# A change to a kernel

A Trainium2 kernel in raw Bass. Each change is traced through the code before it is run; then its result is given, and at the end why.

## The inputs

From the reference program:

~~~python
kernel_name = 'mk_decoder_preln_d2_seqx_r4_838b66'
~~~

The reference program's inputs, by name, type and shape:

~~~text
x: float32 [16, 256, 256]
ctx_768: float32 [16, 120, 192]
L0_attn_in_proj_w: float32 [768, 256]
L0_attn_out_proj_w: float32 [256, 256]
L0_attn_ln_gamma: float32 [256]
L0_attn_ln_beta: float32 [256]
L0_xattn_wq: float32 [256, 256]
L0_xattn_bq: float32 [256]
L0_xattn_wk: float32 [256, 192]
L0_xattn_bk: float32 [256]
L0_xattn_wv: float32 [256, 192]
L0_xattn_bv: float32 [256]
L0_xattn_wo: float32 [256, 256]
L0_xattn_bo: float32 [256]
L0_ffn_kernel: float32 [256, 256]
L0_ffn_bias: float32 [256]
L0_ffn_a: float32 [256, 16]
L0_ffn_b: float32 [16, 256]
L1_attn_q_w: float32 [256, 256]
L1_attn_q_b: float32 [256]
L1_attn_k_w: float32 [256, 256]
L1_attn_k_b: float32 [256]
L1_attn_v_w: float32 [256, 256]
L1_attn_v_b: float32 [256]
L1_attn_o_w: float32 [256, 256]
L1_attn_o_b: float32 [256]
L1_attn_qn_scale: float32 [256]
L1_attn_kn_scale: float32 [256]
L1_xattn_Wq: float32 [256, 256]
L1_xattn_bq: float32 [256]
L1_xattn_Wk: float32 [192, 256]
L1_xattn_bk: float32 [256]
L1_xattn_Wv: float32 [192, 256]
L1_xattn_bv: float32 [256]
L1_ffn_expert_weights: float32 [64, 256, 256]
L1_ffn_hyperplanes: float32 [256, 6]
~~~

## The kernel

This version passes the check below. Parts that the changes do not touch are left out, as marked.

~~~python
from contextlib import ExitStack
import numpy as np
import concourse.bass as bass
from concourse import mybir
ALU = mybir.AluOpType
ACT = mybir.ActivationFunctionType
F32 = mybir.dt.float32
BF16 = mybir.dt.bfloat16
I32 = mybir.dt.int32
AX_X = mybir.AxisListType.X
P = 128
B = 16
S = 256
D = 256
H = 16
HD = D // H
TT = S // P
KT = D // P
SC = 120
C = 192
HH = P // HD
BF_PARTS = 3
PAIRS = [(0, 0), (0, 1), (1, 0), (0, 2), (2, 0), (1, 1)]
STACK = len(PAIRS) * HD
STACK_M = STACK + BF_PARTS
# ... lines 26 to 31 left out
SLOTS = 4
W_NAMES = ["in_q", "in_k", "in_v", "in_o", "x_q", "x_k", "x_v", "x_o", "l_q", "l_k", "l_v", "l_o"]
def rope_tables():
    inv = (1.0 / np.float32(10000.0) ** (np.arange(0, HD, 2, dtype=np.float32) / np.float32(HD))).astype(np.float32)
    freqs = np.arange(S, dtype=np.float32)[:, None] * inv[None, :]
    emb = np.concatenate([freqs, freqs], axis=-1)
    cos, sin = np.cos(emb).astype(np.float32), np.sin(emb).astype(np.float32)
    sin = sin * np.where(np.arange(HD) % 2 == 0, -1.0, 1.0).astype(np.float32)
    out = []
    for t in (cos, sin):
        t = t.reshape(TT, P, 1, HD, 1).transpose(1, 0, 2, 3, 4)
        out.append(np.ascontiguousarray(np.broadcast_to(t, (P, TT, KT, HD, HH)).reshape(P, TT * D)).astype(np.float32))
# ... lines 44 to 55 left out
def setup_stage(nc, t, d):
    with ExitStack() as ctx:
        stage_sems = ctx.enter_context(StageSemaphores(nc))
        sem = lambda name: stage_sems.new(name)
        sb = lambda name, shape, dt: ctx.enter_context(nc.sbuf_tensor(name, shape, dt))
# ... lines 61 to 69 left out
        lora_a = sb("lora_a", [P, 2, HD], F32)
        lora_b = sb("lora_b", [HD, D], F32)
        lora_aT = sb("lora_aT", [HD, KT, P], F32)
# ... lines 73 to 77 left out
        ps = [ctx.enter_context(nc.psum_tensor(f"setup_ps{i}", [P, 2, D], F32)) for i in range(4)]
# ... lines 79 to 102 left out
        block = ctx.enter_context(nc.Block())
        @block.sync
        def _(sp):
            for j, name in enumerate(W_NAMES):
                src = w_src[name]
                sp.dma_start(raw[:, j, :, 0:src.shape[1]], src.rearrange("(t p) f -> p t f", p=P)).then_inc(w_in, 16)
            for j, name in enumerate(("x_bv", "l_bq", "l_bk", "l_bv")):
                sp.dma_start(rows[0:1, j, :], d[name].rearrange("(a n) -> a n", a=1)).then_inc(small_in, 16)
            for name in ("x_bo", "l_bo", "ffn_bias"):
                sp.dma_start(rows3[name][0:1, :], d[name].rearrange("(a n) -> a n", a=1)).then_inc(small_in, 16)
            with nc.allow_non_contiguous_dma(reason="a vector of 256 spread over partitions"):
                for j, name in enumerate(("ln_gamma", "ln_beta", "qn", "kn")):
                    sp.dma_start(cols[:, j, :], d[name].rearrange("(t p) -> p t", p=P)).then_inc(small_in, 16)
                for name in ("x_bq", "x_bk"):
                    for m in range(KT):
                        sp.dma_start(t["col_" + name][:, m:m + 1],
                                      d[name].rearrange("(m h c) -> m c h", h=HH, c=HD)[m]).then_inc(small_in, 16)
                for name in ("c_bq", "c_bk"):
                    sp.dma_start(t["col_" + name][:, :], d[name].rearrange("(t p) -> p t", p=P)).then_inc(small_in, 16)
            sp.dma_start(ffn_w[:, :, :], d["ffn_w"].rearrange("(t p) f -> p t f", p=P)).then_inc(small_in, 16)
            sp.dma_start(lora_a[:, :, :], d["ffn_a"].rearrange("(t p) f -> p t f", p=P)).then_inc(small_in, 16)
            sp.dma_start(lora_b[:, :], d["ffn_b"]).then_inc(small_in, 16)
            sp.dma_start(t["hyper"][:, :, :], d["hyper"].rearrange("(t p) f -> p t f", p=P)).then_inc(small_in, 16)
            sp.dma_start(t["cos"][:, :], d["cos"]).then_inc(small_in, 16)
            sp.dma_start(t["sin"][:, :], d["sin"]).then_inc(small_in, 16)
            sp.wait_ge(x_in, 64)
            sp.wait_ge(small_in, 16 * 23)
# ... lines 130 to 144 left out
        def _(pool):
# ... lines 146 to 152 left out
            constants = [(k[STACK:STACK_M, :], 1.0) for k in t["kstack"]]
            for v in t["v"]:
                constants += [(v[:, :, :, HD + 1:32], 0.0), (v[:, :, :, HD:HD + 1], 1.0)]
# ... lines 156 to 162 left out
        def _(dve):
# ... lines 164 to 171 left out
            for j, name in enumerate(W_NAMES):
                if name[-1] in "qk":
                    dve.wait_ge(w_ps, j + 1)
                    for k, rows_k in enumerate((P, C - P if name == "x_k" else P)):
                        out = t["wT"][0:rows_k, j, k, :].rearrange("p (m c h) -> p m h c", m=KT, c=HD)
                        in_ = ps[j % 4][0:rows_k, k, :].rearrange("p (m h c) -> p m h c", m=KT, c=HD)
# ... lines 178 to 197 left out
            for j, col in ((0, 0), (1, 0), (2, 0), (8, 2), (9, 3)):
                for k in range(KT):
                    dve.tensor_scalar(t["wT"][:, j, k, :], t["wT"][:, j, k, :], cols[:, col, k:k + 1], None,
                                      ALU.mult).then_inc(scaled, 1)
            for j, name in enumerate(("bc_x_v", "bc_l_q", "bc_l_k", "bc_l_v", "bc_x_o", "bc_l_o", "bc_ffn")):
                dve.wait_ge(bcast_ps, j + 1)
                out, in_ = t[name][:, :], ps[j % 2][:, 0, :]
                if name in ("bc_l_q", "bc_l_k"):
                    out = out.rearrange("p (m c h) -> p m h c", m=KT, c=HD)
                    in_ = in_.rearrange("p (m h c) -> p m h c", m=KT, c=HD)
# ... lines 208 to 227 left out
            dve.tensor_copy(lora_aT[:, :, :], ps[2][0:HD, 0, :].rearrange("p (k c) -> p k c", k=KT)).then_inc(aT_ok, 1)
# ... lines 229 to 231 left out
        def _(pe):
# ... lines 233 to 250 left out
                        pe.matmul(ps[2][:, 0, j * KT + m:j * KT + m + 1], t["wT"][:, j, k, m * P:(m + 1) * P],
                                  cols[:, 1, k:k + 1], start=(k == 0), stop=(k == KT - 1))
            for k in range(KT):
                i = pe.matmul(ps[3][:, 0, :], beta_bc[:, k, :], t["wT"][:, 2, k, :], start=(k == 0), stop=(k == KT - 1))
            i.then_inc(bias_ps, 1)
            pe.wait_ge(small_in, 16 * 23)
            pe.wait_ge(ones_ok, 1)
            srcs = [rows[0:1, j, :] for j in range(4)] + [rows3[n][0:1, :] for n in ("x_bo", "l_bo", "ffn_bias")]
            for j, src in enumerate(srcs):
                if j >= 2:
                    pe.wait_ge(bcast_out, j - 1)
                pe.matmul(ps[j % 2][:, 0, :], ones[0:1, :], src, start=True, stop=True).then_inc(bcast_ps, 1)
            pe.wait_ge(bias_out, 1)
            for k in range(KT):
                i = pe.transpose(ps[2][0:HD, 0, k * P:(k + 1) * P], lora_a[:, k, :], ident[:, :])
            i.then_inc(aT_ps, 1)
            pe.wait_ge(aT_ok, 1)
            for k in range(KT):
                i = pe.matmul(ps[3][:, k, :], lora_aT[:, k, :], lora_b[:, :], start=True, stop=True)
            i.then_inc(ab_ps, 1)
KINDS = ("self", "cross", "sigmoid")
UNITS = len(KINDS) * B
FIRST, LAST = -4, UNITS + 1
FFN_LAG = 26
COPY_DMAS = len(PAIRS) * 16
ORDERS = {
    "self": """
        np sT0 s qa s qb p0q dq0 s sT1 s pv2 e0 pv3 o1 e1 s
        ka s kb p0k dk0 oT1 sT2 s e2 p1q dq1 p2q dq2 sT3 e3 nT p1k dk1 s p2k dk2 va rows vb s
        pv0 pv1 o0 s aT s sT4 e4 s z cl s sT5 e5 oT0 xb s
        sT6 e6 pa st fac cx pb s sT7 e7 s""",
    "cross": """
        np sT0 qa qb p0q dq0 sT1 s pv2 e0 pv3 o1 e1 s
        ka kb p0k dk0 oT1 s p1q dq1 nT p1k dk1 s va fr vb p2q dq2 p2k dk2 rows rope_q rope_k
        sT2 e2 aT s sT3 fxb fz pv0 pv1 cx s o0 e3 xb cl
        s pa z st fst fac ffac pb s qT oT0 fa fb kT""",
    "sigmoid": """
        sT0 qa qb rope_q sT1 p0q dq0 pv2 e0 pv3 o1 e1 ka kb rope_k
        sT2 p1q dq1 p0k dk0 fr oT1 e2 sT3 va vb rows p1k dk1 p2q dq2 e3
        pv0 pv1 o0 aT p2k dk2 sT4 fxb st fz e4 sT5 pa z pb e5 xb
        sT6 fst fac ffac qT e6 fa fb sT7 oT0 kT e7""",
}
LEAD = {"sT": 0, "e": 0, "pv": 0, "va": 1, "vb": 1, "nT": 1, "np": 1, "s": 2, "qa": 3, "qb": 3, "ka": 3, "kb": 3, "rope_q": 3,
        "rope_k": 3, "z": 4, "rows": 4, "xb": 4, "cx": 4, "cl": 5, "qT": 3, "kT": 3, "o1": -1, "oT1": -1, "aT": -1,
        "pa": -1, "pb": -1, "st": -2, "fac": -2, "o0": 0, "oT0": 0}
FFN = {"fr": 0, "fxb": 0, "fz": 0, "fa": 0, "fb": 0, "fst": -1, "ffac": -1}
def kind_of(u):
    return KINDS[u // B]
def chunks_of(u):
    return 4 if kind_of(u) == "cross" else 4 * TT
def maxima_of(u):
    return {"self": TT * H * S // 512, "cross": TT * H // 4, "sigmoid": 0}[kind_of(u)]
def split_unit(p):
    if p + 3 < 2 * B:
        return p + 3
    return p + 2 if p + 2 >= 2 * B else None
def jobs_of(p):
    kind = kind_of(min(max(p, 0), UNITS - 1))
    seen, out = {"s": 0}, []
    for word in ORDERS[kind].split():
        job, i = word, 0
        if word[0:2] in ("sT", "pv") or word in ("o0", "o1", "oT0", "oT1") or word[0] == "e":
            job, i = word[:-1], int(word[-1])
        if job in FFN:
            b = p - FFN_LAG + FFN[job]
# ... lines 316 to 323 left out
        lead = -1 if word in ("pv2", "pv3") else LEAD[word] if word in LEAD else LEAD[job]
# ... lines 325 to 334 left out
        if job in ("nT", "np") and its == "sigmoid":
            continue
        if job in ("cx", "cl") and its != "cross":
            continue
        if job in ("qT", "kT", "rope_q", "rope_k") and its != "sigmoid":
# ... lines 340 to 349 left out
def layers_stage(nc, t, d):
    ring = {}
    for p in PERIODS:
        for job, u, i in ORDER[p]:
            if job in ("s", "vb", "oT", "pb", "fb") or job in ("qb", "kb") and kind_of(u) == "sigmoid":
                ring[job, u, i] = len(ring)
    copied = {}
    for p in PERIODS:
        for job, u, i in ORDER[p]:
            if job in ("z", "fz", "cx", "nT", "aT", "qT", "kT") or job in ("qb", "kb") and kind_of(u) != "sigmoid":
                copied[job, u, i] = len(copied)
    chunk, pv, rows_no, stats_no, xb_no = (numbered(names) for names in (
        ("sT",), ("pv",), ("rows", "fr"), ("st", "fst"), ("xb", "fxb")))
    z_no = numbered(("z", "fz"))
    z_jobs = list(z_no)
    with ExitStack() as ctx:
        stage_sems = ctx.enter_context(StageSemaphores(nc))
        sem = lambda name: stage_sems.new("l_" + name)
        sb = lambda name, shape, dt: ctx.enter_context(nc.sbuf_tensor("l_" + name, shape, dt))
        st = sb("st", [P, TT, 6], F32)
        z = [sb(f"z{i}", [P, TT * D], F32) for i in range(2)]
        zT = [sb(f"zT{i}", [P, KT, S], F32) for i in range(3)]
        ffn_zT = sb("ffn_zT", [P, KT, S], F32)
        whole = {"q": sb("q", [P, KT * S], F32), "k": sb("k", [P, KT * S], F32)}
        parts = {w: [[sb(f"{w}part{p}{i}", [P, KT * S], BF16) for i in range(BF_PARTS)] for p in range(2)] for w in "qk"}
        probs = [sb(f"probs{i}", [P, 4 * S], F32) for i in range(4)]
        o_sb = [sb(f"o{i}", [P, 2, S], F32) for i in range(2)]
        dsum = sb("dsum", [P, TT, 8], F32)
        rden = [sb(f"rden{i}", [P, TT, 8], F32) for i in range(2)]
        attn = sb("attn", [P, TT, D], F32)
        attnT = sb("attnT", [P, KT, S], F32)
        cx = [sb(f"cx{i}", [SC, C], F32) for i in range(2)]
        cxT = [sb(f"cxT{i}", [P, 2, SC], F32) for i in range(3)]
        tok = {"q": sb("tokq", [P, TT * D], F32), "k": sb("tokk", [P, TT * D], F32)}
        tok_sin = sb("tok_sin", [P, TT * D], F32)
        nmax = [sb(f"nmax{i}", [P, TT, H], F32) for i in range(2)]
        nrest = sb("nrest", [P, TT, H], F32)
# ... lines 387 to 394 stand in the diff
        copy_full, copy_empty = sem("copy_full"), sem("copy_empty")
        sT_ps, p_ok = sem("sT_ps"), sem("p_ok")
        pv_ps, o_ok = sem("pv_ps"), sem("o_ok")
        rows_ok, xb_ok, stats_ok, factors_ok = sem("rows_ok"), sem("xb_ok"), sem("stats_ok"), sem("factors_ok")
        n_ok, n_dma = sem("n_ok"), sem("n_dma")
        cx_dma = [sem(f"cx_dma{i}") for i in range(2)]
        stack_dma = {w: [sem(f"{w}_dma{i}") for i in range(2)] for w in "qk"}
        first_ok = {w: {False: sem(w + "_first"), True: sem(w + "_first_sig")} for w in "qk"}
        rest_ok = {w: {False: sem(w + "_rest"), True: sem(w + "_rest_sig")} for w in "qk"}
        second_ok = {w: sem(w + "_second") for w in "qk"}
        third_ok = {w: {False: sem(w + "_third"), True: sem(w + "_third_sig")} for w in "qk"}
        tok_ok = {w: sem("tok_" + w) for w in "qk"}
        rot_ok = {w: sem("rot_" + w) for w in "qk"}
        dve_own, pool_own = sem("dve_own"), sem("pool_own")
        block = ctx.enter_context(nc.Block())
        def width(u):
            return SC if kind_of(u) == "cross" else S
        def sig(u):
            return kind_of(u) == "sigmoid"
        def nth(u):
            return u - 2 * B + 1 if sig(u) else u + 1
        def copies_of(u):
            return COPY_DMAS * (u // 2 + 1)
        def last_chunk(u):
            return chunk["sT", u, chunks_of(u) - 1]
# ... lines 420 to 429 left out
        chunk_list = list(chunk)
        def factors_after(which, b):
            return factor_counts[which, b]
        factor_counts = {}
        total = 0
        for p in PERIODS:
            if p in (-4, -3, -2):
                lo, hi = ((0, 2), (2, 6), (6, B))[p + 4]
                total += (hi - lo) * TT
                for b in range(lo, hi):
                    factor_counts["start", b] = total
            for job, u, i in ORDER[p]:
                if job == "fac":
                    total += TT
                    factor_counts[kind_of(u), u % B] = total
                elif job == "ffac":
                    total += TT
                    factor_counts["ffn", u] = total
        @block.sync
        def _(sp):
            def load_context(u):
                if u - 2 >= B:
                    sp.wait_ge(copy_full, copied["cx", u - 2, 0] + 1)
# ... lines 453 to 459 stand in the diff
                wd = S if w == "q" else width(u)
                for r, pair in enumerate(PAIRS):
                    if pair["qk".index(w)] == part:
                        dst = stack[r * HD:(r + 1) * HD, 0:H * wd].rearrange("c (h x) -> c h x", h=HH)
                        sp.dma_start(dst, parts[w][u % 2][part][:, 0:KT * wd]).then_inc(stack_dma[w][u % 2], 16)
            for p in PERIODS:
                for job, u, i in ORDER[p]:
                    if job == "cl":
                        load_context(u)
                    elif job[0] == "d":
                        stack_rows(job[1], int(job[2]), u)
        def first_part(eng, w, u):
            wd = KT * (S if w == "q" else width(u))
            eng.wait_ge(copy_empty, copied[(w + "T" if sig(u) else w + "b"), u, 0] + 1)
            if u >= 2:
                eng.wait_ge(stack_dma[w][u % 2], copies_of(u - 2))
            src, first = whole[w][:, 0:wd], parts[w][u % 2][0][:, 0:wd]
            eng.tensor_copy(first, src).then_inc(first_ok[w][sig(u)], 1)
            eng.wait_ge(first_ok[w][sig(u)], nth(u))
            eng.tensor_tensor(src, src, first, ALU.subtract).then_inc(rest_ok[w][sig(u)], 1)
        def third_part(eng, w, u):
            wd = KT * (S if w == "q" else width(u))
            eng.wait_ge(second_ok[w], u + 1)
            p3 = parts[w][u % 2]
            eng.tensor_tensor(p3[2][:, 0:wd], whole[w][:, 0:wd], p3[1][:, 0:wd], ALU.subtract).then_inc(third_ok[w][sig(u)], 1)
        @block.gpsimd
        def _(pool):
# ... lines 487 to 491 left out
            def factors(lo, hi, second_eps):
                f = t["factors"][:, :, lo:hi]
                var = t["mv"][:, 2 * lo:2 * hi].rearrange("p (c two) -> p c two", two=2)[:, :, 1]
                half = t["minus_half"][:, lo:hi]
                link(pool.tensor_scalar(f[:, 3], var, EPS_LN, None, ALU.add))
                i = pool.tensor_tensor(f[:, 0], f[:, 3], half, ALU.pow)
                if second_eps is not None:
# ... lines 499 to 502 left out
                    link(pool.tensor_tensor(f[:, 1], f[:, 3], half, ALU.pow))
# ... lines 504 to 519 left out
            def maximum_parts(u):
                pool.wait_ge(ring_empty, ring["s", u, maxima_of(u) - 1] + 1)
# ... lines 522 to 528 left out
            def rotate(w, u):
                n = u - 2 * B + 1
                pool.wait_ge(tok_ok[w], n)
                pair = lambda a: a[:, :].rearrange("p (x two h) -> p x two h", two=2, h=HH)
# ... lines 533 to 535 left out
                pool.tensor_tensor(tok[w][:, :], tok[w][:, :], tok_sin[:, :], ALU.add).then_inc(rot_ok[w], 1)
                pool.wait_ge(rot_ok[w], n)
            for p in PERIODS:
                if p in (-4, -3, -2):
                    lo, hi = ((0, 2), (2, 6), (6, B))[p + 4]
                    factors(lo * TT, hi * TT, EPS_LN)
                for job, u, i in ORDER[p]:
                    if job == "np":
                        maximum_parts(u)
                    elif job == "fac":
                        after_unit(u)
                    elif job == "ffac":
                        after_linear(u)
                    elif job in ("p0q", "p0k") and not sig(u):
                        first_part(pool, job[2], u)
                    elif job in ("p2q", "p2k") and not sig(u):
                        third_part(pool, job[2], u)
                    elif job == "xb":
                        add_bias(job, u, t["bc_l_o" if sig(u) else "bc_x_o"])
                    elif job == "fxb":
                        add_bias(job, u, t["bc_ffn"])
                    elif job in ("rope_q", "rope_k"):
                        rotate(job[-1], u)
        @block.scalar
# ... lines 560 to 571 stand in the diff
                copy_out("z", u)
                act.activation(zT[u % 3][:, :, :].rearrange("p k s -> p (k s)"), copy_bank[:, :], ACT.Identity).then_inc(copy_empty, 1)
            def transposed_linear_rows(b):
                copy_out("fz", b)
                act.activation(ffn_zT[:, :, :].rearrange("p k s -> p (k s)"), copy_bank[:, :], ACT.Identity).then_inc(copy_empty, 1)
            def transposed_context(u):
                copy_out("cx", u)
                act.activation(cxT[u % 3][:, 0, :], copy_bank[:, 0:SC], ACT.Identity)
                act.activation(cxT[u % 3][0:C - P, 1, :], copy_bank[0:C - P, SC:2 * SC], ACT.Identity).then_inc(copy_empty, 1)
            def projected(w, u):
                copy_out(w + "b", u)
                if u > 0:
                    act.wait_ge(third_ok[w][False], nth(u - 1))
                wd = S if w == "q" else width(u)
                col = t[("col_x_b" if kind_of(u) == "cross" else "col_in_") + w]
                for j in range(KT):
                    i = act.activation(whole[w][:, j * wd:(j + 1) * wd], copy_bank[:, j * wd:(j + 1) * wd], ACT.Identity,
                                       bias=col[:, j:j + 1])
                i.then_inc(copy_empty, 1)
            def rotated(w, u):
                copy_out(w + "T", u)
                act.wait_ge(third_ok[w][sig(u - 1)], nth(u - 1))
                act.activation(whole[w][:, :], copy_bank[:, :], ACT.Identity).then_inc(copy_empty, 1)
            def second_part(w, u):
                act.wait_ge(rest_ok[w][sig(u)], nth(u))
                wd = KT * (S if w == "q" else width(u))
                act.activation(parts[w][u % 2][1][:, 0:wd], whole[w][:, 0:wd], ACT.Identity).then_inc(second_ok[w], 1)
            def maxima_rows(u):
# ... lines 600 to 602 left out
                act.activation(nT[:, :], copy_bank[0:BF_PARTS * H, 0:S // 2].bitcast(BF16), ACT.Identity).then_inc(copy_empty, 1)
                act.wait_ge(copy_empty, copied["nT", u, 0] + 1)
                dst = qstack[u % SLOTS][STACK:STACK_M, :].rearrange("c (h x) -> c h x", h=H)
                act.dma_start(dst, nT[:, :]).then_inc(n_dma, 16)
            def outputs(u, half):
                act.wait_ge(pv_ps, pv["pv", u, 2 * half + 1] + 1)
                if u > 0:
                    act.wait_ge(ring_full, ring["oT", u - 1, half] + 1)
                act.activation(o_sb[half][:, :, :], o_bank[:, :, :], ACT.Identity).then_inc(o_ok, 1)
            def attended(u):
                copy_out("aT", u)
                if u > 0:
                    act.wait_ge(ring_full, ring["pb", u - 1, 0] + 1)
                act.activation(attnT[:, :, :].rearrange("p k s -> p (k s)"), copy_bank[:, :], ACT.Identity).then_inc(copy_empty, 1)
            for p in PERIODS:
                for job, u, i in ORDER[p]:
                    if job == "e":
                        exponentials(u, i)
                    elif job == "z":
                        transposed_rows(u)
                    elif job == "fz":
                        transposed_linear_rows(u)
                    elif job == "cx":
                        transposed_context(u)
                    elif job in ("qb", "kb") and not sig(u):
                        projected(job[0], u)
                    elif job in ("qT", "kT"):
                        rotated(job[0], u)
                    elif job in ("p1q", "p1k"):
                        second_part(job[2], u)
                    elif job == "nT":
                        maxima_rows(u)
                    elif job == "o":
                        outputs(u, i)
                    elif job == "aT":
                        attended(u)
        @block.vector
        def _(dve):
            own = [0]
            def link(i):
                own[0] += 1
# ... lines 644 to 650 stand in the diff
                n = rows_no[job, u, 0]
                if job == "fr":
                    dve.wait_ge(factors_ok, factors_after("cross", u))
                    which = 0
                else:
                    dve.wait_ge(factors_ok, factors_after({"self": "start", "cross": "self", "sigmoid": "ffn"}[kind_of(u)], u % B))
                    which = 2 if kind_of(u) == "self" else 0
                if n >= 2:
                    dve.wait_ge(copy_full, copied[z_jobs[n - 2]] + 1)
                assert z_jobs[n] == ("fz" if job == "fr" else "z", u, 0)
                for tt in range(TT):
                    c = u % B * TT + tt
                    i = dve.tensor_scalar(z[n % 2][:, tt * D:(tt + 1) * D], t["x"][:, tile_of(u, tt)],
                                          t["mv"][:, 2 * c:2 * c + 1], t["factors"][:, which, c:c + 1], ALU.subtract, ALU.mult)
                i.then_inc(rows_ok, 1)
            def maxima(u, i):
                sk = width(u)
                hb = 512 // sk
                per = H // hb
                filled("s", u, i)
                if i == 0 and u >= 2:
                    dve.wait_ge(n_ok, u - 1)
                tt, h0 = i // per, i % per * hb
                dve.tensor_reduce(nmax[u % 2][:, tt, h0:h0 + hb], bank("s", u, i)[:, 0:hb * sk].rearrange("p (h k) -> p h k", h=hb),
                                  AX_X, ALU.max, negate=True).then_inc(ring_empty, 1)
            def values(u):
# ... lines 677 to 679 left out
                kp, kc = (SC, 1) if kind_of(u) == "cross" else (P, TT)
                bias = t[{"self": "bc_in_v", "cross": "bc_x_v", "sigmoid": "bc_l_v"}[kind_of(u)]]
                for k in range(kc):
                    src = bank("vb", u)[0:kp, k * D:(k + 1) * D].rearrange("p (h c) -> p h c", c=HD)
                    i = dve.tensor_tensor(v[u % 2][0:kp, k, :, 0:HD], src,
                                          bias[0:kp, :].rearrange("p (h c) -> p h c", c=HD), ALU.add)
                i.then_inc(ring_empty, 1)
            def token_major(w, u):
# ... lines 688 to 694 left out
                i.then_inc(ring_empty, 1)
                dve.wait_ge(ring_empty, ring[w + "b", u, 0] + 1)
                dve.sem_inc(tok_ok[w], 1)
            def normalise(u, half):
                filled("oT", u, half)
                heads = bank("oT", u, half)[:, :].rearrange("p (t h c) -> p t h c", t=TT, c=32)
                den = heads[:, :, :, HD]
                if sig(u):
                    link(dve.tensor_scalar(dsum[:, :, :], den, EPS_RENORM, None, ALU.add))
                    den = dsum[:, :, :]
                link(dve.reciprocal(rden[half][:, :, :], den))
                if u > 0:
                    dve.wait_ge(copy_full, copied["aT", u - 1, 0] + 1)
                out = attn[:, :, half * P:(half + 1) * P].rearrange("p t (h c) -> p t h c", c=HD)
                dve.tensor_tensor(out, heads[:, :, :, 0:HD], rden[half][:, :, :].unsqueeze(3).broadcast_to((P, TT, 8, HD)),
                                  ALU.mult).then_inc(ring_empty, 1)
            def residual(job, u):
                filled(job, u)
                if job == "fb":
# ... lines 714 to 717 left out
                dve.tensor_tensor(x_u, bank(job, u)[:, :], x_u, ALU.add).then_inc(ring_empty, 1)
            def stats(u, after):
                dve.wait_ge(ring_empty, ring[after, u, 0] + 1)
# ... lines 721 to 727 left out
                dve.wait_ge(stats_ok, stats_no["fst" if after == "fb" else "st", u, 0] + 1)
            for p in PERIODS:
                for job, u, i in ORDER[p]:
                    if job in ("rows", "fr"):
                        rows(job, u)
                    elif job == "s":
                        maxima(u, i)
                    elif job == "vb":
                        values(u)
                    elif job in ("qb", "kb") and sig(u):
                        token_major(job[0], u)
                    elif job == "oT":
                        normalise(u, i)
                    elif job in ("pb", "fb"):
                        residual(job, u)
                    elif job in ("st", "fst"):
                        stats(u, "fb" if job == "fst" else "pb")
                    elif job in ("p0q", "p0k") and sig(u):
                        first_part(dve, job[2], u)
                    elif job in ("p2q", "p2k") and sig(u):
                        third_part(dve, job[2], u)
        @block.tensor
        def _(pe):
# ... lines 751 to 759 stand in the diff
                    pe.wait_ge(copy_empty, n)
                return copy_bank
            def scores(u, c):
                g = chunk["sT", u, c]
                kp = SC if kind_of(u) == "cross" else P
                rows_used = STACK if sig(u) else STACK_M
                if c == 0:
                    for w in "qk":
# ... lines 768 to 783 stand in the diff
                if group % 2 == 0 and (u, group) != (0, 0):
                    pe.wait_ge(o_ok, 2 * u + group // 2)
                per = chunks_of(u) // 4
# ... lines 787 to 793 stand in the diff
                                      stop=(kt == per - 1), skip_group_check=True)
                i.then_inc(pv_ps, 1)
            def row_maxima(u, i):
                if i == 0:
                    for w in "qk":
                        pe.wait_ge(stack_dma[w][u % 2], copies_of(u))
                out = ring_slot("s", u, i)
                sk = width(u)
                hb = 512 // sk
                per = H // hb
                tt, h0 = i // per, i % per * hb
                for j in range(hb):
                    m = pe.matmul(out[:, j * sk:(j + 1) * sk],
                                  qstack[u % SLOTS][0:STACK, (h0 + j) * S + tt * P:(h0 + j) * S + (tt + 1) * P],
                                  kstack[u % SLOTS][0:STACK, (h0 + j) * sk:(h0 + j + 1) * sk], start=True, stop=True)
                m.then_inc(ring_full, 1)
            def transpose_rows(src, out):
                for k in range(KT):
                    for tt in range(TT):
                        i = pe.transpose(out[:, k * S + tt * P:k * S + (tt + 1) * P],
                                         src[:, tt * D + k * P:tt * D + (k + 1) * P], ident[:, :])
                return i
            def normalised(job, u):
                n = z_no[job, u, 0]
                pe.wait_ge(rows_ok, n + 1)
                transpose_rows(z[n % 2], copy_slot(job, u)).then_inc(copy_full, 1)
            def context(u):
                pe.wait_ge(cx_dma[u % 2], 16 * ((u - B) // 2 + 1))
                out = copy_slot("cx", u)
                pe.transpose(out[:, 0:SC], cx[u % 2][:, 0:P], ident[0:SC, 0:SC])
                pe.transpose(out[0:C - P, SC:2 * SC], cx[u % 2][:, P:C], ident[0:SC, 0:SC]).then_inc(copy_full, 1)
            def project_features(w, u, mt):
                cross_k = w == "k" and kind_of(u) == "cross"
                if mt == 0:
                    pe.wait_ge(copy_empty, copied["cx" if cross_k else "z", u, 0] + 1)
                    copy_slot(w + "b", u)
                wd = S if w == "q" else width(u)
                src = cxT[u % 3] if cross_k else zT[u % 3]
                for k in range(KT):
                    kp = (P, C - P)[k] if cross_k else P
                    i = pe.matmul(copy_bank[:, mt * wd:(mt + 1) * wd], t["wT"][0:kp, W[kind_of(u)] + "qk".index(w), k, mt * P:(mt + 1) * P],
                                  src[0:kp, k, 0:wd], start=(k == 0), stop=(k == KT - 1))
                if mt == KT - 1:
                    i.then_inc(copy_full, 1)
            def project_tokens(w, job, u, tt):
                from_context = kind_of(u) == "cross"
                if tt == 0:
                    pe.wait_ge(copy_empty, copied["cx" if from_context else "z", u, 0] + 1)
# ... lines 842 to 848 stand in the diff
                    kp = (P, C - P)[k] if from_context else P
                    i = pe.matmul(out[0:kq, tt * D:(tt + 1) * D], src[0:kp, k, tt * P:tt * P + kq],
                                  t["wT"][0:kp, W[kind_of(u)] + "qkv".index(w), k, :], start=(k == 0), stop=(k == KT - 1))
                if from_context or tt == 1:
                    i.then_inc(ring_full, 1)
            def maxima_transposed(u):
                pe.wait_ge(n_ok, u + 1)
                out = copy_slot("nT", u)
                for tt in range(TT):
                    i = pe.transpose(out[0:BF_PARTS * H, tt * P // 2:(tt + 1) * P // 2].bitcast(BF16),
                                     nparts[:, tt, :, :].rearrange("p a h -> p (a h)"), t["ident_bf"][:, :])
                i.then_inc(copy_full, 1)
            def outputs_transposed(u, half):
                pe.wait_ge(o_ok, 2 * u + half + 1)
                out = ring_slot("oT", u, half)
                for tt in range(TT):
                    for g in range(2):
                        i = pe.transpose(out[:, (tt * 2 + g) * P:(tt * 2 + g + 1) * P], o_sb[half][:, g, tt * P:(tt + 1) * P], ident[:, :])
                i.then_inc(ring_full, 1)
            def attention_transposed(u):
                pe.wait_ge(ring_empty, ring["oT", u, 1] + 1)
                out = copy_slot("aT", u)
                for k in range(KT):
                    for tt in range(TT):
                        i = pe.transpose(out[:, k * S + tt * P:k * S + (tt + 1) * P], attn[:, tt, k * P:(k + 1) * P], ident[:, :])
                i.then_inc(copy_full, 1)
            def project_out(u, tt):
# ... lines 876 to 882 stand in the diff
                if tt == TT - 1:
                    i.then_inc(ring_full, 1)
            def linear(b, tt):
# ... lines 886 to 892 stand in the diff
                if tt == TT - 1:
                    i.then_inc(ring_full, 1)
            for p in PERIODS:
                for job, u, i in ORDER[p]:
                    if job == "sT":
                        scores(u, i)
                    elif job == "pv":
                        times_values(u, i)
                    elif job == "s":
                        row_maxima(u, i)
                    elif job in ("z", "fz"):
                        normalised(job, u)
                    elif job == "cx":
                        context(u)
                    elif job in ("qa", "qb", "ka", "kb") and not sig(u):
                        project_features(job[0], u, "ab".index(job[1]))
                    elif job in ("qa", "qb", "ka", "kb"):
                        project_tokens(job[0], job[0] + "b", u, "ab".index(job[1]))
                    elif job in ("va", "vb"):
                        project_tokens("v", "vb", u, "ab".index(job[1]))
                    elif job in ("qT", "kT"):
                        pe.wait_ge(rot_ok[job[0]], u - 2 * B + 1)
                        transpose_rows(tok[job[0]], copy_slot(job, u)).then_inc(copy_full, 1)
# ... lines 916 to 921 left out
                    elif job in ("pa", "pb"):
                        project_out(u, "ab".index(job[1]))
                    elif job in ("fa", "fb"):
# ... lines 925 to 930 left out
    for job in TAIL_ORDER.split():
        if job in ("mean", "hash", "choose"):
# ... lines 933 to 936 left out
        elif job in ("rows2", "z2"):
# ... lines 938 to 941 left out
def tail_stage(nc, t, d):
    SCALE = D ** -0.5
# ... lines 944 to 949 left out
    with ExitStack() as ctx:
        stage_sems = ctx.enter_context(StageSemaphores(nc))
        sem = lambda name: stage_sems.new("t_" + name)
        sb = lambda name, shape, dt: ctx.enter_context(nc.sbuf_tensor("t_" + name, shape, dt))
        ps = lambda name: ctx.enter_context(nc.psum_tensor("t_" + name, [P, 512], F32))
# ... lines 955 to 958 left out
        zT = [sb(f"zT{i}", [P, KT, S], F32) for i in range(2)]
        cx = [sb(f"cx{i}", [SC, C], F32) for i in range(2)]
        cxT = [sb(f"cxT{i}", [P, 2, SC], F32) for i in range(2)]
        qT = [sb(f"qT{i}", [P, KT, S], F32) for i in range(2)]
# ... lines 963 to 966 left out
        probs = sb("probs", [P, TT, SC], F32)
        sums = [sb(f"sums{i}", [P, TT], F32) for i in range(2)]
        rden = sb("rden", [P, TT], F32)
        pT = sb("pT", [SC, S], F32)
        z2 = sb("z2", [P, TT * D], F32)
        z2T = [sb(f"z2T{i}", [P, KT, S], F32) for i in range(ROWS)]
# ... lines 973 to 982 left out
        pT_half = s_bank[:, S:2 * S]
# ... lines 984 to 994 left out
        block = ctx.enter_context(nc.Block())
# ... lines 996 to 1009 left out
        def _(sp):
            def load_context(b):
                if b >= 2:
                    sp.wait_ge(ctx_ps, ctx_no("cx", b - 2) + 1)
                sp.dma_start(cx[b % 2][:, :], d["ctx"][b]).then_inc(cx_dma[b % 2], 16)
            def load_experts(g):
                sp.wait_ge(picked_ok, g + 1)
                row = picked_row[0:1, g * 2 * PER:(g + 1) * 2 * PER]
                sp.dma_start(row, picked[:, :]).then_inc(picked_dma, 16)
                sp.wait_ge(picked_dma, 16 * (g + 1))
                for c in range(g * PER, (g + 1) * PER):
                    if c >= EXPERTS:
                        sp.wait_ge(both_ok, c - EXPERTS + 1)
                    load_expert(sp, c, 0)
                    if g < B // GROUP - 1:
                        load_expert(sp, c, 1)
            def store_rows(b):
                sp.wait_ge(y_ok, b + 1)
                sp.dma_start(d["out"][b].rearrange("(t p) f -> p t f", p=P),
                             t["x"][:, b * TT * D:(b + 1) * TT * D].rearrange("p (t f) -> p t f", t=TT)).then_inc(store, 16)
            for name in ("c_wq", "c_wk", "c_wv"):
                sp.dma_start(w[name][:, 0, :], d[name][0:P, :]).then_inc(w_dma, 16)
                rest = d[name].shape[0] - P
                sp.dma_start(w[name][0:rest, 1, :], d[name][P:P + rest, :]).then_inc(w_dma, 16)
            sp.dma_start(bc_v[:, :], d["c_bv"].rearrange("(a n) -> a n", a=1).broadcast_to((P, D))).then_inc(w_dma, 16)
# ... lines 1035 to 1042 left out
            sp.wait_ge(store, 16 * B)
# ... lines 1044 to 1070 left out
        def _(act):
            def exponentials(b):
# ... lines 1073 to 1077 left out
                for tt in range(TT):
                    i = act.activation(probs[:, tt, :], s_bank[:, tt * SC:(tt + 1) * SC], ACT.Exp, bias=nbias[b % 2][:, tt:tt + 1],
                                       scale=SCALE, accum_out=sums[b % 2][:, tt:tt + 1])
                i.then_inc(exp_ok, 1)
            def queries(b):
# ... lines 1083 to 1085 left out
                for j in range(KT):
                    i = act.activation(qT[b % 2][:, j, :], q_bank[:, j * S:(j + 1) * S], ACT.Identity, bias=t["col_c_bq"][:, j:j + 1])
# ... lines 1088 to 1107 left out
            def rows_and_sums(b):
# ... lines 1109 to 1111 left out
                for k in range(KT):
                    for tt in range(TT):
                        i = act.activation(z2T[b % ROWS][:, k, tt * P:(tt + 1) * P], rows_bank[:, k * S + tt * P:k * S + (tt + 1) * P],
# ... lines 1115 to 1245 left out
        def _(pe):
            ident = t["ident"]
            def transpose_rows(src, out):
                for k in range(KT):
                    for tt in range(TT):
                        i = pe.transpose(out[:, k * S + tt * P:k * S + (tt + 1) * P],
# ... lines 1252 to 1275 left out
            def queries(b):
# ... lines 1277 to 1281 left out
                for j in range(KT):
                    for k in range(KT):
                        i = pe.matmul(q_bank[:, j * S:(j + 1) * S], w["c_wq"][:, k, j * P:(j + 1) * P], zT[b % 2][:, k, :],
                                      start=(k == 0), stop=(k == KT - 1))
                i.then_inc(q_ps, 1)
            def keys(b):
                pe.wait_ge(ctx_out, ctx_no("k", b))
                for j in range(KT):
                    for k, kp in ((0, P), (1, C - P)):
                        i = pe.matmul(ctx_bank[:, j * SC:(j + 1) * SC], w["c_wk"][0:kp, k, j * P:(j + 1) * P], cxT[b % 2][0:kp, k, :],
                                      start=(k == 0), stop=(k == 1))
                i.then_inc(ctx_ps, 1)
            def values(b):
# ... lines 1295 to 1299 left out
                for k, kp in ((0, P), (1, C - P)):
                    i = pe.matmul(v_bank[0:SC, 0:D], cxT[b % 2][0:kp, k, :], w["c_wv"][0:kp, k, :], start=(k == 0), stop=(k == 1))
                i.then_inc(v_ps, 1)
            def probabilities(b):
# ... lines 1304 to 1306 left out
                for tt in range(TT):
                    i = pe.transpose(pT_half[0:SC, tt * P:(tt + 1) * P], probs[:, tt, :], ident[:, :])
# ... lines 1309 to 1356 left out
def decoder_kernel(nc, d):
    with ExitStack() as ctx:
        def sb(name, shape, dt, scope=ctx):
            return scope.enter_context(nc.sbuf_tensor(name, shape, dt))
# ... lines 1361 to 1367 left out
        with ExitStack() as layers:
# ... lines 1369 to 1372 left out
            for name in ("qstack", "kstack"):
                t[name] = [sb(f"{name}{i}", [STACK_M, H * S], BF16, layers) for i in range(SLOTS)]
# ... lines 1375 to 1381 left out
_INS = {
    "x": "x", "ctx": "ctx_768", "in_proj": "L0_attn_in_proj_w", "out_proj": "L0_attn_out_proj_w",
# ... lines 1384 to 1394 left out
def kernel(**inputs):
# ... lines 1396 to 1405 left out
    d["out"] = nc.dram_tensor("out_y", (B, S, D), _mybir.dt.float32, kind="ExternalOutput").ap()
# ... lines 1407 to 1409 left out
~~~

## The check

Each version is built for the chip and then run in the instruction-level simulator with its race detector on. The run must end, and the outputs must be finite and agree with the reference within bounds. A version can fail by a data race, a semaphore race, a deadlock, NaN or inf, wrong values, a read of memory that it has not written, or a refusal by the build. The simulator fills memory that was never written with NaN and refuses most reads of bytes that still belong to an earlier tile. The race detector takes semaphore waits and drains, with what follows from them, as order. Queue order serves between TensorE's matmuls and transposes, except in the row-tile case below; on another engine it does not order a compute instruction's write after an earlier compute instruction's read, whatever the distance. It also counts as data races, when nothing orders them, two engines on one PSUM bank and 32-partition quadrant, reads included; two matmuls from different row tiles of one tiling mode into one bank and quadrant; and two Pool instructions in which different Q7 cores both read or both write the same 16 partitions, the cores being counted from each operand's start partition. A wait on an engine's compute instruction covers its earlier compute instructions. Most reads of SBUF or PSUM bytes last written under another tensor's name are refused, padding included.

## Change 1, to the kernel above

~~~diff
--- before.py
+++ after.py
@@ -387,8 +387,8 @@
         nparts = sb("nparts", [P, TT, BF_PARTS, H], BF16)
         nT = sb("nT", [BF_PARTS * H, S], BF16)
         qstack, kstack, v = t["qstack"], t["kstack"], t["v"]
-        sT = [ctx.enter_context(nc.psum_tensor(f"l_sT{i}", [P, 4 * S], F32)) for i in range(2)]
-        ring_bank = [ctx.enter_context(nc.psum_tensor(f"l_ring{i}", [P, 512], F32)) for i in range(2)]
+        sT = [ctx.enter_context(nc.psum_tensor(f"l_sT{i}", [P, 2 * S], F32)) for i in range(3)]
+        ring_bank = [ctx.enter_context(nc.psum_tensor(f"l_ring{i}", [P, 512], F32)) for i in range(3)]
         copy_bank = ctx.enter_context(nc.psum_tensor("l_copy", [P, 512], F32))
         o_bank = ctx.enter_context(nc.psum_tensor("l_o", [P, 2, S], F32))
         ring_full, ring_empty = sem("ring_full"), sem("ring_empty")
@@ -453,7 +453,7 @@
                 sp.dma_start(cx[u % 2][:, :], d["ctx"][u - B]).then_inc(cx_dma[u % 2], 16)
             def stack_rows(w, part, u):
                 if w + str(part) in ("q0", "k0") and u >= SLOTS:
-                    sp.wait_ge(sT_ps, last_chunk(u - SLOTS) + 1)
+                    sp.wait_ge(sT_ps, 2 * last_chunk(u - SLOTS) + 2)
                 ready = second_ok[w] if part == 1 else (first_ok if part == 0 else third_ok)[w][sig(u)]
                 sp.wait_ge(ready, u + 1 if part == 1 else nth(u))
                 stack = (qstack if w == "q" else kstack)[u % SLOTS]
@@ -560,12 +560,14 @@
         def _(act):
             def exponentials(u, c):
                 g = chunk["sT", u, c]
-                act.wait_ge(sT_ps, g + 1)
                 if g >= 4:
                     act.wait_ge(pv_ps, pv[pv_of(g - 4)] + 1)
                 kp = SC if kind_of(u) == "cross" else P
-                act.activation(probs[g % 4][0:kp, :], sT[g % 2][0:kp, :], ACT.Sigmoid if sig(u) else ACT.Exp,
-                               scale=HD ** -0.5).then_inc(p_ok, 1)
+                for half in range(2):
+                    n = 2 * g + half
+                    act.wait_ge(sT_ps, n + 1)
+                    act.activation(probs[g % 4][0:kp, half * 2 * S:(half + 1) * 2 * S], sT[n % 3][0:kp, :],
+                                   ACT.Sigmoid if sig(u) else ACT.Exp, scale=HD ** -0.5).then_inc(p_ok, 1)
             def copy_out(job, u):
                 act.wait_ge(copy_full, copied[job, u, 0] + 1)
             def transposed_rows(u):
@@ -644,7 +646,7 @@
                 i.then_inc(dve_own, 1)
                 dve.wait_ge(dve_own, own[0])
             def bank(job, u, i=0):
-                return ring_bank[ring[job, u, i] % 2]
+                return ring_bank[ring[job, u, i] % 3]
             def filled(job, u, i=0):
                 dve.wait_ge(ring_full, ring[job, u, i] + 1)
             def rows(job, u):
@@ -751,9 +753,9 @@
             ident = t["ident"]
             def ring_slot(job, u, i=0):
                 n = ring[job, u, i]
-                if n >= 2:
-                    pe.wait_ge(ring_empty, n - 1)
-                return ring_bank[n % 2]
+                if n >= 3:
+                    pe.wait_ge(ring_empty, n - 2)
+                return ring_bank[n % 3]
             def copy_slot(job, u):
                 n = copied[job, u, 0]
                 if n >= 1:
@@ -768,16 +770,18 @@
                         pe.wait_ge(stack_dma[w][u % 2], copies_of(u))
                     if not sig(u):
                         pe.wait_ge(n_dma, 16 * (u + 1))
-                if g >= 2:
-                    pe.wait_ge(p_ok, g - 1)
                 group, kt = c * 4 // chunks_of(u), c % (chunks_of(u) // 4)
-                for j in range(4):
-                    h = 4 * group + j
-                    col = h % HH * KT + h // HH
-                    i = pe.matmul(sT[g % 2][0:kp, j * S:(j + 1) * S],
-                                  kstack[u % SLOTS][0:rows_used, col * width(u) + kt * kp:col * width(u) + (kt + 1) * kp],
-                                  qstack[u % SLOTS][0:rows_used, col * S:(col + 1) * S], start=True, stop=True)
-                i.then_inc(sT_ps, 1)
+                for half in range(2):
+                    n = 2 * g + half
+                    if n >= 3:
+                        pe.wait_ge(p_ok, n - 2)
+                    for j in range(2):
+                        h = 4 * group + 2 * half + j
+                        col = h % HH * KT + h // HH
+                        i = pe.matmul(sT[n % 3][0:kp, j * S:(j + 1) * S],
+                                      kstack[u % SLOTS][0:rows_used, col * width(u) + kt * kp:col * width(u) + (kt + 1) * kp],
+                                      qstack[u % SLOTS][0:rows_used, col * S:(col + 1) * S], start=True, stop=True)
+                    i.then_inc(sT_ps, 1)
             def times_values(u, group):
                 if group == 0:
                     pe.wait_ge(ring_empty, ring["vb", u, 0] + 1)
@@ -787,7 +791,7 @@
                 kp = SC if kind_of(u) == "cross" else P
                 for kt in range(per):
                     g = chunk["sT", u, group * per + kt]
-                    pe.wait_ge(p_ok, g + 1)
+                    pe.wait_ge(p_ok, 2 * g + 2)
                     for j in range(4):
                         i = pe.matmul(o_bank[32 * j:32 * (j + 1), group % 2, :], v[u % 2][0:kp, kt, 4 * group + j, :],
                                       probs[g % 4][0:kp, j * S:(j + 1) * S], start=(group % 2 == 0 and kt == 0),
@@ -842,7 +846,7 @@
                     ring_slot(job, u)
                 if from_context and tt == 1:
                     return
-                out = ring_bank[ring[job, u, 0] % 2]
+                out = ring_bank[ring[job, u, 0] % 3]
                 kq = SC if from_context else P
                 src = cxT[u % 3] if from_context else zT[u % 3]
                 for k in range(KT):
@@ -876,7 +880,7 @@
                 if tt == 0:
                     pe.wait_ge(copy_empty, copied["aT", u, 0] + 1)
                     ring_slot("pb", u)
-                out = ring_bank[ring["pb", u, 0] % 2]
+                out = ring_bank[ring["pb", u, 0] % 3]
                 for k in range(KT):
                     i = pe.matmul(out[:, tt * D:(tt + 1) * D], attnT[:, k, tt * P:(tt + 1) * P], t["wT"][:, W[kind_of(u)] + 3, k, :],
                                   start=(k == 0), stop=(k == KT - 1))
@@ -886,7 +890,7 @@
                 if tt == 0:
                     pe.wait_ge(copy_empty, copied["fz", b, 0] + 1)
                     ring_slot("fb", b)
-                out = ring_bank[ring["fb", b, 0] % 2]
+                out = ring_bank[ring["fb", b, 0] % 3]
                 for k in range(KT):
                     i = pe.matmul(out[:, tt * D:(tt + 1) * D], ffn_zT[:, k, tt * P:(tt + 1) * P], t["ffn"][:, k, :],
                                   start=(k == 0), stop=(k == KT - 1))
~~~

### Trace

1. The hunks, in order.
 - PSUM: `sT` goes from two tensors `[P, 4 * S]` to three `[P, 2 * S]`; `ring_bank` goes from two to three.
 - `stack_rows`: the wait on `sT_ps` becomes `2 * last_chunk(u - SLOTS) + 2`.
 - `exponentials`: two half activations per chunk, each waiting `sT_ps >= n + 1`, reading `sT[n % 3]` and incrementing `p_ok`. The `pv_ps` wait now stands ahead of both.
 - `bank` and `ring_slot`: modulus 3, wait `ring_empty >= n - 2`.
 - `scores`: two halves of two matmuls, each half waiting `p_ok >= n - 2` and incrementing `sT_ps`.
 - `times_values`: waits `p_ok >= 2 * g + 2`.
 - `project_tokens`, `project_out`, `linear`: modulus 3.

2. PSUM space. A bank is 2 KiB per partition, 512 fp32. Before: `sT` 2 x 2 banks, ring 2, copy 1, `o_bank` `[P, 2, 256]` 1, total 8. After: `sT` 3 x 1, ring 3, copy 1, `o_bank` 1, total 8. This fits exactly. Each matmul writes `j * S:(j + 1) * S` with j in 0..1, so columns 0..511 of one bank; legal.

3. Do the counts of `sT_ps` agree? Chunk g gives increments 2g+1 and 2g+2. `stack_rows` needs the whole last chunk L: `2 * L + 2`. Right. ACT half n waits n+1. Right. `p_ok` has the same numbering, and `times_values` needs both halves of chunk g: `2 * g + 2`. Right.

4. Does the head mapping hold? Old h was `4 * group + j`, column block j of `probs`. Now half 1, j 0 gives h = 4*group+2, `sT` columns 0..255, and the activation puts them in `probs` columns 512..767, block 2. `times_values` reads block j for head `4 * group + j`. The values agree.

5. Is a reused `sT` bank safe? Half n writes `sT[n % 3]`, last read by exponential half n-3, which makes `p_ok` n-2. `pe.wait_ge(p_ok, n - 2)` is that value: n=3 waits 1, n=4 waits 2, n=5 waits 3. No race there.

6. The ring. Slot n reuses that of n-3, whose consumer makes `ring_empty` n-2. The printed wait, `pe.wait_ge(ring_empty, n - 2)`, matches. All printed users of `ring_bank` take modulus 3: `bank`, `ring_slot`, `project_tokens`, `project_out`, `linear`. Looser by one slot, it adds no wait that the old code lacked.

7. The `p_ok` waits are different: are they stricter than before anywhere? Old chunk g waited `p_ok >= g - 1` in chunks, so chunk g-2 was done. New half 0, n=2g, waits 2g-2, so chunk g-2 is done: the same. New half 1, n=2g+1, waits 2g-1, so the first half of chunk g-1 is done as well. The PE therefore now stalls inside `scores` of chunk g until ACT has begun chunk g-1. That is a new dependency, and its partner on ACT needs a look.

8. What does ACT need before it does chunk g-1's first half? It needs `sT_ps`, which the PE has already given for chunk g-1, and `act.wait_ge(pv_ps, pv[pv_of(g - 4)] + 1)` for that chunk's own g. `pv_of` stands in left-out lines; `probs[g % 4]` is overwritten, so it must name the `pv` that reads chunk g-4. From `times_values`, group i reads chunks `group * per + kt`, with per = 8/4 = 2 for a self unit. The question is whether that `pv` precedes the stalled `sT` in PE order.

9. Period 0, unit 0, self. Order: `sT0 ... sT1 s pv2 e0 pv3 o1 e1`.
 - sT0: n=0 and 1, no wait.
 - sT1: n=2 no wait; n=3 waits `p_ok >= 1`, from e0. e0 has g=0, below 4, so no `pv_ps` wait. ACT reaches it: `pv2`, `pv3` and `o1` would belong to unit -1. This passes.
 - sT2: n=5 waits `p_ok >= 3`, from e1, no `pv` wait.
 - sT3 needs e2's first half; `e2` precedes `sT3`.
 - e4, g=4: chunk 0, so `pv0`; the order has `pv0 pv1 o0 s aT s sT4 e4`, `pv0` well ahead.
 - sT5 needs e4; sT6 needs e5 (chunk 1, `pv0`); sT7 needs e6 (chunk 2, `pv1`). All these `pv` come before the `sT` in question.

 Unit 0 runs through.

10. Period 1, unit 1, self. Chunks are 8..15. LEAD gives `sT` and `e` lead 0, and `lead = -1 if word in ("pv2", "pv3")`, so `pv2` in this period is group 2 of unit 0, reading chunks 4 and 5.
 - sT0, g=8: n=16 waits `p_ok >= 14`, n=17 waits 15; e6 and e7 of unit 0 supply these. e7, g=7, waits for chunk 3's reader, `pv1` of unit 0, already issued.
 - sT1, g=9: n=18 waits `p_ok >= 16`, given by e7. n=19 waits `p_ok >= 17`, which is the first half of chunk 8, that is e0 of unit 1.
 - e0, g=8: ACT waits for `pv_of(4)`. Chunk 4 of unit 0 lies in group 4 // 2 = 2, so it is `pv2` of unit 0.
 - The order string has `sT1 s pv2 e0`: `pv2` stands after `sT1`, and no other word of either period issues group 2 of unit 0.

11. Can the PE reach `pv2` another way? The loop in `block.tensor` is `for job, u, i in ORDER[p]`, and the wait sits in the PE's own instruction stream ahead of the second pair of matmuls. The PE stream is in order; the reorder window pulls LDWEIGHTS ahead, not a later matmul past a wait. So `pv2` is not issued until `p_ok` reaches 17.

 Can ACT give `p_ok` 17 otherwise? `p_ok` is incremented only in `exponentials`, and the first half activation of chunk 8 stands behind the `pv_ps` wait. `pv_ps` comes only from `times_values`. Both sides wait for ever.

12. Would the old code have stalled the same way? sT1 with g=9 waited `p_ok >= 8` chunks, e7 of unit 0, so the PE went on to `pv2`, and e0 followed. This confirms that the cycle comes from the added third-bank wait. Lines 316 to 349, which fill ORDER, are partly left out; the printed words keep `pv2` after `sT1` in all three order strings. In the cross string the earlier `pv` is less critical, since 4 chunks per unit make g-4 fall in `pv0`; the self cycle occurs long before.

13. Weighing. Space, modulus, counts and head mapping agree. The one fault is a certain cycle on every schedule: PE at sT1 of unit 1 waits `p_ok >= 17`, ACT at e0 of unit 1 waits for `pv2` of unit 0, and `pv2` is queued behind that PE wait. Nothing earlier in unit 0 shows a race or a wrong value. The forecast is a hang in the second self unit.

Verdict before the run: it deadlocks (chance of passing: 3 in 100).

### Result

The version deadlocked.

~~~text
DeadlockException: Deadlock detected!
simulate(): machine quiescent with 20 timeline(s) still parked — deadlock:
  core 0 I-1544: parked on SemWait { wait: SyncWait { sync_type: semaphore, id: 103, ant_name: Some("l_copy_empty"), wait_mode: sem_ge_imm, wait_value: Some(17), wait_reg: None }, receive_overhead_ns: 8 }
  core 0 I-3117: parked on SemWait { wait: SyncWait { sync_type: semaphore, id: 106, ant_name: Some("l_pv_ps"), wait_mode: sem_ge_imm, wait_value: Some(3), wait_reg: None }, receive_overhead_ns: 4 }
  core 0 I-516: parked on SemWait { wait: SyncWait { sync_type: semaphore, id: 122, ant_name: Some("l_k_first"), wait_mode: sem_ge_imm, wait_value: Some(5), wait_reg: None }, receive_overhead_ns: 0 }
  core 0 I-6046: parked on SemWait { wait: SyncWait { sync_type: semaphore, id: 100, ant_name: Some("l_ring_full"), wait_mode: sem_ge_imm, wait_value: Some(55), wait_reg: None }, receive_overhead_ns: 7 }
[cut]
~~~

## Trying a fix

Steps 10 and 11 found it: l_pv_ps parked at 3 is e0 of unit 1 awaiting pv2 of unit 0, which the PE queues behind sT1's wait for p_ok 17. Moving pv2 ahead of sT1 in all three orders supplies it; the sigmoid units and the first cross unit repeat the cycle.

~~~diff
--- before.py
+++ after.py
@@ -276,15 +276,15 @@
 ORDERS = {
     "self": """
-        np sT0 s qa s qb p0q dq0 s sT1 s pv2 e0 pv3 o1 e1 s
+        np sT0 s qa s qb p0q dq0 s pv2 sT1 s e0 pv3 o1 e1 s
         ka s kb p0k dk0 oT1 sT2 s e2 p1q dq1 p2q dq2 sT3 e3 nT p1k dk1 s p2k dk2 va rows vb s
         pv0 pv1 o0 s aT s sT4 e4 s z cl s sT5 e5 oT0 xb s
         sT6 e6 pa st fac cx pb s sT7 e7 s""",
     "cross": """
-        np sT0 qa qb p0q dq0 sT1 s pv2 e0 pv3 o1 e1 s
+        np sT0 qa qb p0q dq0 pv2 sT1 s e0 pv3 o1 e1 s
         ka kb p0k dk0 oT1 s p1q dq1 nT p1k dk1 s va fr vb p2q dq2 p2k dk2 rows rope_q rope_k
         sT2 e2 aT s sT3 fxb fz pv0 pv1 cx s o0 e3 xb cl
         s pa z st fst fac ffac pb s qT oT0 fa fb kT""",
     "sigmoid": """
-        sT0 qa qb rope_q sT1 p0q dq0 pv2 e0 pv3 o1 e1 ka kb rope_k
+        sT0 qa qb rope_q pv2 sT1 p0q dq0 e0 pv3 o1 e1 ka kb rope_k
         sT2 p1q dq1 p0k dk0 fr oT1 e2 sT3 va vb rows p1k dk1 p2q dq2 e3
         pv0 pv1 o0 aT p2k dk2 sT4 fxb st fz e4 sT5 pa z pb e5 xb
~~~

pv2 needs only the previous unit's exponentials and o0, all earlier, so pv_ps reaches 3 before the PE waits for p_ok 17. No ACT job stands between sT1 and e0; every later sT follows the exponential it awaits. Counts, banks and the relative order of the pv jobs stay as they are. The remaining risk is a left-out line tied to word order, or a race that the third ring bank exposes behind the hang. Chance of passing: 87 in 100.

The patched version passed the check.

The run confirms the cure: `sT1` still waits for `e0` and `e0` for `pv2`, but `pv2` is now issued ahead of `sT1`, so the cycle is gone, and no second fault shows in the check; the patched version was not run on a chip. The cause's "the sigmoid units" is too wide: at the first one, g-4 is chunk 0 of a cross unit, read by `pv0`, already issued. There and in later cross units the move is not needed. It gives up issuing `sT1` ahead of `pv2`; the banks and halves stay.

## Why change 1 failed

The deciding rule is from the code: a wait ahead in one engine's stream holds the later matmuls, and the Trainium skill's page "TensorE: Matmul & The Clock Gate" keeps matmuls in program order. Before the change, the `p_ok` wait of `sT1` named chunk g-2, whose exponential belonged to the previous unit and needed nothing that the PE had yet to issue, so the PE went on to `pv2`. A chip would hang too.

The trace in hindsight. The forecast was right, and steps 10 and 11 decided it. Step 12 is false where it says of the cross units that "4 chunks per unit make g-4 fall in `pv0`": for the first cross unit, g-4 is chunk 4 of the last self unit, whose reader is `pv2`, and the cross string of the failing version also puts it after `sT1`. That would have hung there as well (not run), though the self cycle comes first. Step 7 says that the PE stalls until ACT has "begun chunk g-1"; `p_ok` must count its finished first half. The contents of `pv_of` and part of the ORDER construction rested on left-out lines; the results, the pass of the patched version included, fit both readings.

To carry over. When the depth or the grain of a ring of buffers changes, recompute which earlier consumer each new wait names, then check in every issue-order string that whatever this consumer needs from the waiting engine is issued before the waiting instruction, boundary units between kinds included.
